# A change to a kernel

A Trainium2 kernel in raw Bass for eight cores. Each change is traced through the code before it is run; then its result is given, and at the end why.

## The kernel

This version passes the check below. Parts that the changes do not touch are left out, as marked.

~~~python
import numpy as np
import collections
import contextlib
import concourse.bass as bass
import concourse.mybir as mybir
from concourse.bass_utils import run_bass_kernel_spmd
F32 = mybir.dt.float32
BF16 = mybir.dt.bfloat16
AF = mybir.ActivationFunctionType
ALU = mybir.AluOpType
AX = mybir.AxisListType
NCORES = 8
T = 4096
G = 8
TC = 512
NCH = T // TC
def sems(nc, st, names):
    return {n: st.enter_context(nc.semaphore(n)) for n in names.split()}
def wait(e, sem, v):
    if v > 0:
        e.wait_ge(sem, v)
def cols(ch):
    return slice(ch * TC, (ch + 1) * TC)
def alloc(nc, st):
    D = {}
    d = lambda n, s, k="ExternalInput": nc.dram_tensor(n, list(s), F32, kind=k).ap()
# ... lines 27 to 45 left out
    def tile(ctx, side, name, shape, dt):
        D[name] = ctx.enter_context(nc.sbuf_tensor(name, list(shape), dt, side=side))
    g = lambda n, s, dt: tile(st, "left", n, s, dt)
    g("xs", [128, G, T], BF16)
    g("xn", [128, G, T], BF16)
    D["pbH"] = [st.enter_context(nc.psum_tensor(f"pbH{j}", [128, 1024], F32)) for j in range(4)]
# ... lines 52 to 89 left out
    with contextlib.ExitStack() as s2:
        p = lambda n, s, dt: tile(s2, "right", n, s, dt)
        p("wr_b", [128, 2, G, 1024], BF16)
# ... lines 93 to 105 left out
    with contextlib.ExitStack() as s2:
        p = lambda n, s, dt: tile(s2, "right", n, s, dt)
        p("wqk_b", [128, G, 512], BF16)
        p("wv_b", [128, G, 256], BF16)
        p("wo_b", [128, 2, 1024], BF16)
        p("kaug", [65, 4, 2048], BF16)
        p("qaug", [65, 4, 512], BF16)
        p("vaug", [128, 16, 4, 65], BF16)
        p("sexp", [128, 2, 1024], BF16)
        p("sqst", [64, 2, 512], BF16)
        p("maxk", [1, 8], F32)
        p("rbrow", [1, 1, 512], F32)
        p("rbs", [64, 1, 512], BF16)
        p("ohb", [128, 2, 4, 512], BF16)
    D.update(sems(nc, st, "fence iot vset prm prmp pset"))
    D["xld"] = [[st.enter_context(nc.semaphore(f"xld{i}_{j}")) for j in range(2)] for i in range(G)]
# ... lines 122 to 128 left out
    D.update(sems(nc, st, "w_qk w_v w_o v_one p_k a_k p_ks a_ks v_ks p_v a_v p_qq a_qq p_qs a_qs v_qs a_qn p_sim a_ex p_av a_ln a_rc p_rb a_rb v_oh p_w v_w o_st"))
    return collections.namedtuple("Kern", D)(**D)
def fence(K, e, n):
    e.drain().then_inc(K.fence, 1)
    e.wait_ge(K.fence, 5 * (n + 1))
def pool_setup(K, e):
    e.iota(K.fstg[:, 0, 0:128], [[1, 128]], channel_multiplier=0, allow_small_or_imprecise_dtypes=True)
    e.iota(K.fstg[:, 1, 0:128], [[0, 128]], channel_multiplier=1, allow_small_or_imprecise_dtypes=True).then_inc(K.iot, 1)
    e.wait_ge(K.vset, 1)
    e.iota(K.fstg[0:4, 0, 0:512], [[1, 4], [0, 128]], channel_multiplier=0, allow_small_or_imprecise_dtypes=True)
    e.iota(K.fstg[0:4, 1, 0:512], [[0, 4], [0, 128]], channel_multiplier=1, allow_small_or_imprecise_dtypes=True).then_inc(K.iot, 1)
    e.dma_start(out=K.cent_b[:], in_=K.centT.rearrange("(kg p) m -> p kg m", p=128)).then_inc(K.prmp, 16)
    e.dma_start(out=K.br_b[:], in_=K.brr[:]).then_inc(K.prmp, 16)
    for g in range(G):
        for h in range(2):
            e.dma_start(out=K.xs[:, g, h * 2048:(h + 1) * 2048],
                        in_=K.xT[g * 128:(g + 1) * 128, h * 2048:(h + 1) * 2048]).then_inc(K.xld[g][h], 16)
def sp_setup(K, e):
    for dst, src in ((K.qnw, K.qnw_pp), (K.ebrow, K.ebias), (K.gstg, K.gamma_pp), (K.bias_sb, K.bias_pp), (K.alpha_t, K.alpha)):
        e.dma_start(out=dst[:], in_=src[:]).then_inc(K.prm, 16)
    e.dma_start(out=K.bstmp[:], in_=K.bs_pp.rearrange("e p g -> p e g")).then_inc(K.prm, 16)
PRM = 16 * 6
# ... lines 151 to 169 left out
def pe_setup(K, e):
    e.wait_ge(K.vset, 2)
    e.wait_ge(K.prm, PRM)
    e.wait_ge(K.prmp, 32)
    e.matmul(out=K.pb[0][0:128, 0:16], lhsT=K.ones_row_f32[:], rhs=K.ebrow[:], start=True, stop=True)
    e.matmul(out=K.pb[1][0:128, 0:1], lhsT=K.ones_row_f32[:], rhs=K.alpha_t[:], start=True, stop=True).then_inc(K.pset, 1)
    e.wait_ge(K.vset, 4)
def act_ln(K, e, k):
    sq, mm, var, rt, row, bc, nrm = K.ln[k]
    lnsq = K.lnsq0 if k == 0 else K.lnsq1
    for ch in range(NCH):
# ... lines 181 to 189 left out
def pe_ln(K, e, k):
    sq, mm, var, rt, row, bc, nrm = K.ln[k]
    lnsq = K.lnsq0 if k == 0 else K.lnsq1
    for ch in range(NCH):
        par = ch % 2
        bA, bB, bR, bM = 4 * par, 4 * par + 1, 4 * par + 2, 4 * par + 3
        wait(e, nrm, ch - 1)
        for g in range(G):
            if k == 0:
                e.wait_ge(K.xld[g][ch // 4], 16)
            e.matmul(out=K.pb[bA][0:1, :], lhsT=K.ones_col_bf[:, 0:1], rhs=K.xs[:, g, cols(ch)], start=(g == 0), stop=(g == G - 1))
            e.wait_ge(sq, ch * G + g + 1)
            e.matmul(out=K.pb[bB][0:1, :], lhsT=K.ones_col_bf[:, 0:1], rhs=lnsq[:, par, :], start=(g == 0), stop=(g == G - 1)).then_inc(mm, 1)
        e.wait_ge(row, ch + 1)
        e.matmul(out=K.pb[bR][:], lhsT=K.ones_row_f32[:], rhs=K.srow[:, 3, :], start=True, stop=True)
        e.matmul(out=K.pb[bM][:], lhsT=K.ones_row_f32[:], rhs=K.srow[:, 2, :], start=True, stop=True).then_inc(bc, 1)
def dve_ln(K, e, k):
    sq, mm, var, rt, row, bc, nrm = K.ln[k]
    s = K.srow
    for ch in range(NCH):
# ... lines 210 to 220 left out
        e.reciprocal(out=s[:, 3, :], in_=s[:, 2, :])
# ... lines 222 to 230 left out
def pool_l0(K, e):
    for kg in range(G):
        e.dma_start(out=K.wq_b[:, kg, :], in_=K.wqT[kg * 128:(kg + 1) * 128, :]).then_inc(K.wq_in, 16)
    for h in range(4):
        for kg in range(2):
            e.dma_start(out=K.w0_b[:, h, kg, :], in_=K.w0T[h][kg * 128:(kg + 1) * 128, :]).then_inc(K.wff_in, 16)
        for kg in range(2):
            e.dma_start(out=K.w2_b[:, h, kg, :], in_=K.w2T[h][kg * 128:(kg + 1) * 128, :]).then_inc(K.wff_in, 16)
        for kg in range(4):
            e.dma_start(out=K.w1_b[:, h, kg, :], in_=K.w1T[h][kg * 128:(kg + 1) * 128, :]).then_inc(K.wff_in, 16)
# ... lines 241 to 244 left out
    def mostats(ch, mo):
        e.wait_ge(K.a_q, ch * G + mo + 1)
        if mo == 0:
            wait(e, K.a_rt, 2 * ch)
        e.matmul(out=K.pb[2][0:4, :], lhsT=K.ones_col_bf[:], rhs=K.sqq[:, mo % 2, :], start=(mo == 0), stop=(mo == G - 1))
        e.matmul(out=K.pb[3][0:4, :], lhsT=K.selw[:, mo, :], rhs=K.sqq[:, mo % 2, :], start=(mo == 0), stop=(mo == G - 1)).then_inc(K.p_ms, 1)
    def oacc(ch, h, mb):
        n = ch * 16 + h * 4 + mb
        e.wait_ge(K.v_z, n + 1)
        if mb == 0:
            wait(e, K.v_xs, (ch * 4 + h) * 2)
        for ob in range(2):
            i = e.matmul(out=K.pb[7 if ob else 4][:], lhsT=K.w1_b[:, h, mb, ob * 128:(ob + 1) * 128],
                         rhs=K.zst[:, mb % 2, :], start=(mb == 0), stop=(mb == 3))
        i.then_inc(K.p_oz, 1)
    for ch in range(NCH):
# ... lines 261 to 302 left out
    for ch in range(NCH):
# ... lines 304 to 322 left out
    for ch in range(NCH):
        e.wait_ge(K.a_rt, 2 * ch + 1)
        e.reciprocal(out=q[:, 1, :], in_=q[:, 0, :]).then_inc(K.v_r, 1)
# ... lines 326 to 331 left out
        e.reciprocal(out=q[:, 0, :], in_=q[:, 0, :])
# ... lines 333 to 354 left out
        for kg in range(G):
# ... lines 356 to 363 left out
        for ch in range(NCH):
# ... lines 365 to 404 left out
        c0 = K.col1[:, 2 * s:2 * s + 1]
# ... lines 406 to 415 left out
        e.reciprocal(out=c0, in_=c0)
# ... lines 417 to 431 left out
        for ch in range(NCH):
# ... lines 433 to 461 left out
        e.copy(out=K.gT[:, n * 128:(n + 1) * 128], in_=K.pb[2 + n % 2][0:16, 0:128]).then_inc(K.a_gt, 1)
    e.wait_ge(K.a_gt, 32)
    for c in range(64):
        p, ch = c // 8, c % 8
# ... lines 466 to 482 left out
def sp_moe(K, e):
    for m in range(64):
        i, kg, cc = m // 32, m % 32 // 4, m % 4
        wait(e, K.g_st, m - 1)
        e.dma_start(out=K.stg[:, m % 2, :], in_=K.WsT[i][kg * 128:(kg + 1) * 128, cc * 256:(cc + 1) * 256]).then_inc((K.stg0, K.stg1)[m % 2], 16)
def sp_ffn(K, e):
    for n in range(16):
        kg = n % 8
        if n < 8:
            wait(e, K.v_abs, n - 1)
        else:
            wait(e, K.v_abs, min(n - 1, 8))
            wait(e, K.v_f2, n - 9)
        e.dma_start(out=K.wfstg[:, n % 2, :], in_=K.wfT[kg * 128:(kg + 1) * 128, :]).then_inc((K.wf0, K.wf1)[n % 2], 16)
def pe_ffn(K, e):
    nrm = K.ln[1][6]
    e.wait_ge(K.v_abs, 9)
    e.wait_ge(nrm, NCH)
    e.matmul(out=K.pb[0][0:1, 0:1], lhsT=K.ones_col_f32[:], rhs=K.wfabs[:, 8:9], start=True, stop=True).then_inc(K.p_f1, 1)
    e.wait_ge(K.v_f1, 1)
    e.matmul(out=K.pb[1][0:128, 0:1], lhsT=K.ones_row_f32[:], rhs=K.srow[:, 0, 0:1], start=True, stop=True).then_inc(K.p_f1, 1)
    e.wait_ge(K.v_f2, 8)
    for n in range(64):
        ch, ob = n // 8, n % 8
        wait(e, K.v_ff, n - 3)
        for kg in range(G):
            i = e.matmul(out=K.pb[ob % 4 + 2][:], lhsT=K.tern[:, kg, ob * 128:(ob + 1) * 128], rhs=K.xn[:, kg, cols(ch)],
                         start=(kg == 0), stop=(kg == G - 1))
        i.then_inc(K.p_ff, 1)
def dve_ffn(K, e):
    for kg in range(G):
# ... lines 514 to 525 left out
    for kg in range(G):
# ... lines 527 to 533 left out
    for n in range(64):
        ch, ob = n // 8, n % 8
        x = K.xs[:, ob, cols(ch)]
        e.wait_ge(K.p_ff, n + 1)
        e.tensor_scalar(out=K.fstg[:, ob % 2, :], in0=K.pb[ob % 4 + 2][:], scalar1=K.alph_bc[:, 0:1], scalar2=K.bias_sb[:, ob:ob + 1],
                        op0=ALU.mult, op1=ALU.add).then_inc(K.v_ff, 1)
        e.drain()
        e.tensor_tensor(out=x, in0=x, in1=K.fstg[:, ob % 2, :], op=ALU.add)
def act_rms(K, e):
    for ch in range(NCH):
        par = ch % 2
        for g in range(G):
            n = ch * G + g
            wait(e, K.r_mm, n if g else (ch - 2) * G + G)
            e.square(out=K.rmssq[:, par, :], in_=K.xn[:, g, cols(ch)]).then_inc(K.r_sq, 1)
        e.wait_ge(K.r_mm, ch * G + G)
        wait(e, K.r_row, ch)
        e.activation(out=K.srow[:, 0, :], in_=K.pb[4 * par][0:1, :], func=AF.Sqrt).then_inc(K.r_rt, 1)
def pe_rms(K, e):
    wait(e, K.v_ff, 64)
    for ch in range(NCH):
        par = ch % 2
        wait(e, K.r_rt, ch - 1)
        for g in range(G):
            e.wait_ge(K.r_sq, ch * G + g + 1)
            e.matmul(out=K.pb[4 * par][0:1, :], lhsT=K.ones_col_bf[:, 0:1], rhs=K.rmssq[:, par, :], start=(g == 0), stop=(g == G - 1)).then_inc(K.r_mm, 1)
        e.wait_ge(K.r_row, ch + 1)
        wait(e, K.r_nrm, ch - 1)
        e.matmul(out=K.pb[4 * par + 2][:], lhsT=K.ones_row_f32[:], rhs=K.srow[:, 1, :], start=True, stop=True).then_inc(K.r_bc, 1)
def dve_rms(K, e):
    for ch in range(NCH):
# ... lines 565 to 568 left out
        e.reciprocal(out=K.srow[:, 1, :], in_=K.srow[:, 0, :]).then_inc(K.r_row, 1)
# ... lines 570 to 575 left out
def pool_attn(K, e):
    for it in range(8):
        c0 = 256 * (it % 4)
        wait(e, K.p_qq, 16 * it)
        for kg in range(G):
            rows = slice(kg * 128, (kg + 1) * 128)
            e.dma_start(out=K.wqk_b[:, kg, 0:256], in_=K.wqkv[rows, c0:c0 + 256]).then_inc(K.w_qk, 16)
            e.dma_start(out=K.wqk_b[:, kg, 256:512], in_=K.wqkv[rows, 1024 + c0:1024 + c0 + 256]).then_inc(K.w_qk, 16)
            e.dma_start(out=K.wv_b[:, kg, :], in_=K.wqkv[rows, 2048 + c0:2048 + c0 + 256]).then_inc(K.w_v, 16)
        wait(e, K.p_w, 32 * it)
        for kg in range(2):
            e.dma_start(out=K.wo_b[:, kg, :], in_=K.wout[c0 + kg * 128:c0 + (kg + 1) * 128, :]).then_inc(K.w_o, 16)
def pe_attn(K, e):
    def kstats(kq):
        e.wait_ge(K.a_k, kq + 1)
        wait(e, K.a_ks, kq)
        e.matmul(out=K.pb[2][0:1, :], lhsT=K.ones_col_bf[0:64, 0:1], rhs=K.sqst[:, kq % 2, :], start=True, stop=True).then_inc(K.p_ks, 1)
    def qstats(hq):
        e.wait_ge(K.a_qq, hq + 1)
        wait(e, K.a_qs, hq)
        e.matmul(out=K.pb[2][0:1, :], lhsT=K.ones_col_bf[0:64, 0:1], rhs=K.sqst[:, hq % 2, :], start=True, stop=True).then_inc(K.p_qs, 1)
    def sim(hd, icp, pr, s):
        n = ((hd * 2 + icp // 2) * 8 + pr) * 2 + s
        wait(e, K.a_ex, n - 1)
        for half in range(2):
            jb = 2 * pr + half
            i = e.matmul(out=K.pb[6 * s + half][:], lhsT=K.kaug[:, hd % 4, jb * 128:(jb + 1) * 128], rhs=K.qaug[:, icp + s, :],
                         start=True, stop=True)
        i.then_inc(K.p_sim, 1)
    def out_norm(nq):
        e.wait_ge(K.a_rc, nq + 1)
        e.wait_ge(K.a_qs, (nq // 4) * 4 + 4)
        wait(e, K.a_rb, nq)
        e.matmul(out=K.pb[2][0:64, :], lhsT=K.ones_row_f32[0:1, 0:64], rhs=K.rbrow[:, 0, :], start=True, stop=True).then_inc(K.p_rb, 1)
    e.wait_ge(K.v_one, 1)
    for it in range(8):
        b = it // 4
        e.wait_ge(K.w_qk, 256 * (it + 1))
        e.wait_ge(K.w_v, 128 * (it + 1))
        wait(e, K.v_w, 32 * it)
        for jc in range(4):
            cs = slice(b * 2048 + jc * TC, b * 2048 + (jc + 1) * TC)
            for h in range(4):
                kq = it * 16 + jc * 4 + h
                wait(e, K.a_k, kq - 1)
                for kg in range(G):
                    i = e.matmul(out=K.pb[h % 2][0:64, :], lhsT=K.wqk_b[:, kg, 256 + 64 * h:320 + 64 * h], rhs=K.xn[:, kg, cs],
                                 start=(kg == 0), stop=(kg == G - 1))
                i.then_inc(K.p_k, 1)
                if h:
                    kstats(kq - 1)
            kstats(it * 16 + jc * 4 + 3)
            for t in range(4):
                jb = jc * 4 + t
                nv = it * 16 + jb
                wait(e, K.a_v, nv - 1)
                for kg in range(G):
                    i = e.matmul(out=K.pb[3 + t % 2][0:128, 0:256], lhsT=K.xn[:, kg, b * 2048 + jb * 128:b * 2048 + (jb + 1) * 128],
                                 rhs=K.wv_b[:, kg, :], start=(kg == 0), stop=(kg == G - 1))
                i.then_inc(K.p_v, 1)
        e.wait_ge(K.a_v, 16 * it + 16)
        e.wait_ge(K.a_ks, 16 * it + 16)
        for h in range(4):
            hd = it * 4 + h
            for ic in range(4):
                hq = hd * 4 + ic
                wait(e, K.a_qq, hq - 1)
                wait(e, K.v_oh, hd * 4)
                for kg in range(G):
                    i = e.matmul(out=K.pb[3 + ic % 2][0:64, :], lhsT=K.wqk_b[:, kg, 64 * h:64 * h + 64],
                                 rhs=K.xn[:, kg, b * 2048 + ic * TC:b * 2048 + (ic + 1) * TC], start=(kg == 0), stop=(kg == G - 1))
                i.then_inc(K.p_qq, 1)
                if ic:
                    qstats(hq - 1)
            qstats(hd * 4 + 3)
            for icp in (0, 2):
                e.wait_ge(K.a_qn, hd * 4 + icp + 2)
                sim(hd, icp, 0, 0)
                sim(hd, icp, 0, 1)
                wait(e, K.v_oh, hd * 4 + icp)
                for pr in range(8):
                    for s in range(2):
                        n = ((hd * 2 + icp // 2) * 8 + pr) * 2 + s
                        if pr < 7:
                            sim(hd, icp, pr + 1, s)
                        e.wait_ge(K.a_ex, n + 1)
                        for half in range(2):
                            jb = 2 * pr + half
                            i = e.matmul(out=K.pb[3 + s][0:65, :], lhsT=K.vaug[:, jb, h, :], rhs=K.sexp[:, s, half * 512:half * 512 + 512],
                                         start=(jb == 0), stop=(jb == 15))
                        i.then_inc(K.p_av, 1)
                out_norm(hd * 4 + icp)
                out_norm(hd * 4 + icp + 1)
        e.wait_ge(K.w_o, 32 * (it + 1))
        e.wait_ge(K.v_oh, 16 * it + 16)
        for n in range(32):
            ic, ob = n // 8, n % 8
            wait(e, K.v_w, it * 32 + n - 1)
            for kg in range(2):
                i = e.matmul(out=K.pb[2 if n % 2 == 0 else 5][:], lhsT=K.wo_b[:, kg, ob * 128:(ob + 1) * 128], rhs=K.ohb[:, kg, ic, :],
                             start=(kg == 0), stop=(kg == 1))
            i.then_inc(K.p_w, 1)
def act_attn(K, e):
    def kstats(kq):
        e.wait_ge(K.p_ks, kq + 1)
        wait(e, K.v_ks, kq)
        wait(e, K.v_qs, (kq // 16) * 16)
        e.activation(out=K.srow[:, 3, :], in_=K.pb[2][0:1, :], func=AF.Sqrt).then_inc(K.a_ks, 1)
    def qstats(hq):
        e.wait_ge(K.p_qs, hq + 1)
        e.wait_ge(K.v_ks, (hq // 16) * 16 + 16)
        wait(e, K.v_qs, hq)
        e.activation(out=K.srow[:, 3, :], in_=K.pb[2][0:1, :], func=AF.Sqrt).then_inc(K.a_qs, 1)
        e.wait_ge(K.v_qs, hq + 1)
        wait(e, K.p_sim, (hq // 4) * 32)
        e.copy(out=K.qaug[64:65, hq % 4, :], in_=K.srow[:, 2, :]).then_inc(K.a_qn, 1)
    def out_norm(nq):
        e.wait_ge(K.p_av, (nq // 2) * 16 + 16)
        e.activation(out=K.srow[:, 1, :], in_=K.pb[3 + nq % 2][64:65, :], func=AF.Ln, scale=1099511627776.0).then_inc(K.a_ln, 1)
        wait(e, K.p_rb, nq)
        e.wait_ge(K.a_ln, nq + 1)
        e.activation(out=K.rbrow[:, 0, :], in_=K.srow[:, 1, :], func=AF.Exp, bias=K.cbias[0:1, 2:3], scale=-1.0).then_inc(K.a_rc, 1)
        e.wait_ge(K.p_rb, nq + 1)
        wait(e, K.v_oh, nq)
        e.copy(out=K.rbs[:, 0, :], in_=K.pb[2][0:64, :]).then_inc(K.a_rb, 1)
    for it in range(8):
        for jc in range(4):
            for h in range(4):
                kq = it * 16 + jc * 4 + h
                e.wait_ge(K.p_k, kq + 1)
                wait(e, K.p_sim, it * 128)
                e.copy(out=K.kaug[0:64, h, jc * TC:(jc + 1) * TC], in_=K.pb[h % 2][0:64, :])
                wait(e, K.p_ks, kq - 1)
                e.square(out=K.sqst[:, h % 2, :], in_=K.pb[h % 2][0:64, :]).then_inc(K.a_k, 1)
                if h:
                    kstats(kq - 1)
            kstats(it * 16 + jc * 4 + 3)
            for t in range(4):
                jb = jc * 4 + t
                e.wait_ge(K.p_v, it * 16 + jb + 1)
                wait(e, K.p_av, it * 128)
                for h in range(4):
                    i = e.copy(out=K.vaug[:, jb, h, 0:64], in_=K.pb[3 + t % 2][0:128, 64 * h:64 * h + 64])
                i.then_inc(K.a_v, 1)
        for h in range(4):
            hd = it * 4 + h
            for ic in range(4):
                hq = hd * 4 + ic
                e.wait_ge(K.p_qq, hq + 1)
                wait(e, K.p_sim, hd * 32)
                e.activation(out=K.qaug[0:64, ic, :], in_=K.pb[3 + ic % 2][0:64, :], func=AF.Copy, bias=0.0, scale=0.125)
                wait(e, K.p_qs, hq - 1)
                e.activation(out=K.sqst[:, ic % 2, :], in_=K.pb[3 + ic % 2][0:64, :], func=AF.Square, scale=0.125).then_inc(K.a_qq, 1)
                if ic:
                    qstats(hq - 1)
            qstats(hd * 4 + 3)
            for icp in (0, 2):
                for pr in range(8):
                    for s in range(2):
                        n = ((hd * 2 + icp // 2) * 8 + pr) * 2 + s
                        e.wait_ge(K.p_sim, n + 1)
                        wait(e, K.p_av, n - 1)
                        e.activation(out=K.sexp[:, s, :], in_=K.pbH[3 * s][:, 0:1024], func=AF.Exp).then_inc(K.a_ex, 1)
                out_norm(hd * 4 + icp)
                out_norm(hd * 4 + icp + 1)
def dve_attn(K, e):
    e.memset(K.kaug[64:65, :, :], 1.0)
    e.memset(K.vaug[:, :, :, 64:65], 1.0).then_inc(K.v_one, 1)
    for it in range(8):
        for jc in range(4):
            for h in range(4):
                kq = it * 16 + jc * 4 + h
                e.wait_ge(K.a_ks, kq + 1)
                e.drain()
                e.tensor_reduce(out=K.maxk[:, 4:5], in_=K.srow[:, 3, :], axis=AX.X, op=ALU.max).then_inc(K.v_ks, 1)
                e.drain()
                if jc == 0:
                    e.tensor_copy(out=K.maxk[:, h:h + 1], in_=K.maxk[:, 4:5])
                else:
                    e.tensor_tensor(out=K.maxk[:, h:h + 1], in0=K.maxk[:, h:h + 1], in1=K.maxk[:, 4:5], op=ALU.max)
        e.drain()
        for h in range(4):
            hd = it * 4 + h
            for ic in range(4):
                hq = hd * 4 + ic
                e.wait_ge(K.a_qs, hq + 1)
                wait(e, K.a_qn, hq)
                e.tensor_scalar(out=K.srow[:, 2, :], in0=K.srow[:, 3, :], scalar1=K.maxk[:, h:h + 1], scalar2=-1.0,
                                op0=ALU.mult, op1=ALU.mult).then_inc(K.v_qs, 1)
            for ic in range(4):
                nq = hd * 4 + ic
                e.wait_ge(K.a_rb, nq + 1)
                wait(e, K.p_w, it * 32)
                e.tensor_tensor(out=K.ohb[64 * (h % 2):64 * (h % 2) + 64, h // 2, ic, :], in0=K.pb[3 + ic % 2][0:64, :],
                                in1=K.rbs[:, 0, :], op=ALU.mult).then_inc(K.v_oh, 1)
        for n in range(32):
            ic, ob = n // 8, n % 8
            x = K.xs[:, ob, (it // 4) * 2048 + ic * TC:(it // 4) * 2048 + (ic + 1) * TC]
            e.wait_ge(K.p_w, it * 32 + n + 1)
            e.tensor_tensor(out=x, in0=x, in1=K.pb[2 if n % 2 == 0 else 5][:], op=ALU.add).then_inc(K.v_w, 1)
def pool_store(K, e):
    for half in range(2):
        e.wait_ge(K.v_w, 128 * (half + 1))
        for g in range(G):
            e.dma_start(out=K.out[g * 128:(g + 1) * 128, half * 2048:(half + 1) * 2048],
                        in_=K.xs[:, g, half * 2048:(half + 1) * 2048]).then_inc(K.o_st, 16)
    e.wait_ge(K.o_st, 16 * 16)
def pe_program(K, e):
    pe_setup(K, e)
    pe_ln(K, e, 0)
    pe_l0(K, e)
    fence(K, e, 0)
    pe_moe(K, e)
    fence(K, e, 1)
    pe_ln(K, e, 1)
    pe_ffn(K, e)
    pe_rms(K, e)
    fence(K, e, 2)
    pe_attn(K, e)
# ... lines 795 to 807 left out
def act_program(K, e):
    e.wait_ge(K.vset, 4)
    act_ln(K, e, 0)
    act_l0(K, e)
    fence(K, e, 0)
    act_moe(K, e)
    fence(K, e, 1)
    act_ln(K, e, 1)
    act_rms(K, e)
    fence(K, e, 2)
    act_attn(K, e)
def pool_program(K, e):
    pool_setup(K, e)
    pool_l0(K, e)
    fence(K, e, 0)
    pool_moe(K, e)
    fence(K, e, 1)
    fence(K, e, 2)
    pool_attn(K, e)
    pool_store(K, e)
def sp_program(K, e):
    sp_setup(K, e)
    fence(K, e, 0)
    sp_moe(K, e)
    fence(K, e, 1)
    sp_ffn(K, e)
    fence(K, e, 2)
def build_nc():
    nc = bass.Bass("TRN2", target_bir_lowering=False)
    with contextlib.ExitStack() as st:
        K = alloc(nc, st)
        with nc.Block() as block:
            block.tensor(lambda e: pe_program(K, e))
            block.vector(lambda e: dve_program(K, e))
            block.scalar(lambda e: act_program(K, e))
            block.gpsimd(lambda e: pool_program(K, e))
            block.sync(lambda e: sp_program(K, e))
    return nc
def _prep_weights(inp):
    C = np.ascontiguousarray
# ... lines 848 to 881 left out
~~~

## The check

Each version is built for the chip and then run in the instruction-level simulator with its race detector on. The run must end, and the outputs must be finite and agree with the reference within bounds. A version can fail by a data race, a semaphore race, a deadlock, NaN or inf, wrong values, a read of memory that it has not written, or a refusal by the build. The simulator fills memory that was never written with NaN and refuses most reads of bytes that still belong to an earlier tile. The race detector takes semaphore waits and drains, with what follows from them, as order. Queue order serves between TensorE's matmuls and transposes, except in the row-tile case below; on another engine it does not order a compute instruction's write after an earlier compute instruction's read, whatever the distance. It also counts as data races, when nothing orders them, two engines on one PSUM bank and 32-partition quadrant, reads included; two matmuls from different row tiles of one tiling mode into one bank and quadrant; and two Pool instructions in which different Q7 cores both read or both write the same 16 partitions, the cores being counted from each operand's start partition. A wait on an engine's compute instruction covers its earlier compute instructions. Most reads of SBUF or PSUM bytes last written under another tensor's name are refused, padding included.

## Change 1, to the kernel above

~~~diff
--- before.py
+++ after.py
@@ -43,10 +43,11 @@
     D["alpha"] = d("alpha", [1, 1])
     D["bias_pp"] = d("bias_pp", [128, 8])
     D["out"] = d("out", [1024, T], "ExternalOutput")
+    D["xsd"] = nc.dram_tensor("xsd", [1024, T], BF16, kind="Internal").ap()
+    D["ohd"] = nc.dram_tensor("ohd", [8, 128, G, TC], BF16, kind="Internal").ap()
     def tile(ctx, side, name, shape, dt):
         D[name] = ctx.enter_context(nc.sbuf_tensor(name, list(shape), dt, side=side))
     g = lambda n, s, dt: tile(st, "left", n, s, dt)
-    g("xs", [128, G, T], BF16)
     g("xn", [128, G, T], BF16)
     D["pbH"] = [st.enter_context(nc.psum_tensor(f"pbH{j}", [128, 1024], F32)) for j in range(4)]
     D["pb"] = [D["pbH"][i // 2][:, (i % 2) * 512:(i % 2) * 512 + 512] for i in range(8)]
@@ -89,6 +90,7 @@
         p("zst", [128, 2, 512], BF16)
     with contextlib.ExitStack() as s2:
         p = lambda n, s, dt: tile(s2, "right", n, s, dt)
+        p("xs", [128, G, T], BF16)
         p("wr_b", [128, 2, G, 1024], BF16)
         p("stg", [128, 2, 256], F32)
         p("gT", [16, T], BF16)
@@ -105,18 +107,24 @@
         p("rmssq", [128, 2, 512], BF16)
     with contextlib.ExitStack() as s2:
         p = lambda n, s, dt: tile(s2, "right", n, s, dt)
-        p("wqk_b", [128, G, 512], BF16)
-        p("wv_b", [128, G, 256], BF16)
-        p("wo_b", [128, 2, 1024], BF16)
-        p("kaug", [65, 4, 2048], BF16)
-        p("qaug", [65, 4, 512], BF16)
-        p("vaug", [128, 16, 4, 65], BF16)
-        p("sexp", [128, 2, 1024], BF16)
-        p("sqst", [64, 2, 512], BF16)
-        p("maxk", [1, 8], F32)
-        p("rbrow", [1, 1, 512], F32)
-        p("rbs", [64, 1, 512], BF16)
-        p("ohb", [128, 2, 4, 512], BF16)
+        p("wqk_b", [128, 2, G, 256], BF16)
+        p("wv_b", [128, 2, G, 256], BF16)
+        p("wo_b", [128, G, 1024], BF16)
+        p("kx", [128, 2, 2, 2048], BF16)
+        p("qx", [128, 2, 2, 2048], BF16)
+        p("va", [128, 2, 16, 2, 192], BF16)
+        p("sexp", [128, 3, 1024], BF16)
+        p("sqs", [128, 2, 512], BF16)
+        p("mxc", [128, 2, 8], F32)
+        p("kmx", [128, 1], F32)
+        p("lnc", [128, 4], F32)
+        p("cbr", [128, 2, 8], F32)
+        p("ebs", [128, 2, 8], F32)
+        p("oh", [128, 4, 512], BF16)
+        p("ohl", [128, 2, G, 512], BF16)
+        p("xr", [128, 2, 512], BF16)
+        p("xo", [128, 4, 512], F32)
+        p("pairsel", [128, 128], BF16)
     D.update(sems(nc, st, "fence iot vset prm prmp pset"))
     D["xld"] = [[st.enter_context(nc.semaphore(f"xld{i}_{j}")) for j in range(2)] for i in range(G)]
     D["ln"] = []
@@ -126,7 +134,9 @@
     D.update(sems(nc, st, "p_s p_t v_g1 v_g2 a_e a_gt gr0 gr1 p_gb v_gb v_su p_su0 p_ob v_add wr0 wr1 stg0 stg1 g_st"))
     D.update(sems(nc, st, "wf0 wf1 v_abs p_f1 v_f1 p_f2 v_f2 p_ff v_ff v_fx"))
     D.update(sems(nc, st, "r_sq r_mm r_rt r_row r_bc r_nrm"))
-    D.update(sems(nc, st, "w_qk w_v w_o v_one p_k a_k p_ks a_ks v_ks p_v a_v p_qq a_qq p_qs a_qs v_qs a_qn p_sim a_ex p_av a_ln a_rc p_rb a_rb v_oh p_w v_w o_st"))
+    D.update(sems(nc, st, "x_st w_o v_one p_fill v_fill p_sim a_ex p_av v_oh v_sq v_prod a_lnc a_cb"))
+    for n, k in (("w_qk", 2), ("w_v", 2), ("kx_sw", 2), ("qx_sw", 2), ("ohl_in", 2), ("oh_st", 4), ("xr_in", 2), ("xo_st", 4)):
+        D[n] = [st.enter_context(nc.semaphore(f"{n}{j}")) for j in range(k)]
     return collections.namedtuple("Kern", D)(**D)
 def fence(K, e, n):
     e.drain().then_inc(K.fence, 1)
@@ -494,6 +504,10 @@
             wait(e, K.v_abs, min(n - 1, 8))
             wait(e, K.v_f2, n - 9)
         e.dma_start(out=K.wfstg[:, n % 2, :], in_=K.wfT[kg * 128:(kg + 1) * 128, :]).then_inc((K.wf0, K.wf1)[n % 2], 16)
+    for ch in range(NCH):
+        e.wait_ge(K.v_fx, 8 * ch + 8)
+        e.dma_start(out=K.xsd[:, cols(ch)].rearrange("(g p) t -> p g t", p=128), in_=K.xs[:, :, cols(ch)]).then_inc(K.x_st, 16)
+    e.wait_ge(K.x_st, 16 * NCH)
 def pe_ffn(K, e):
     nrm = K.ln[1][6]
     e.wait_ge(K.v_abs, 9)
@@ -538,7 +552,7 @@
         e.tensor_scalar(out=K.fstg[:, ob % 2, :], in0=K.pb[ob % 4 + 2][:], scalar1=K.alph_bc[:, 0:1], scalar2=K.bias_sb[:, ob:ob + 1],
                         op0=ALU.mult, op1=ALU.add).then_inc(K.v_ff, 1)
         e.drain()
-        e.tensor_tensor(out=x, in0=x, in1=K.fstg[:, ob % 2, :], op=ALU.add)
+        e.tensor_tensor(out=x, in0=x, in1=K.fstg[:, ob % 2, :], op=ALU.add).then_inc(K.v_fx, 1)
 def act_rms(K, e):
     for ch in range(NCH):
         par = ch % 2
@@ -573,213 +587,287 @@
             x = K.xn[:, g, cols(ch)]
             i = e.scalar_tensor_tensor(out=x, in0=x, scalar=K.gp[:, g:g + 1], in1=K.pb[4 * (ch % 2) + 2][:], op0=ALU.mult, op1=ALU.mult)
         i.then_inc(K.r_nrm, 1)
+NU = 16
+def window(u):
+    fl = []
+    if u < NU - 1:
+        w = u + 1
+        v = [("v", u // 2 + 1, j) for j in range(8 * (u % 2), 8 * (u % 2) + 8)] if u // 2 + 1 < NU // 2 else []
+        fl += [("k", w, 0), ("k", w, 1), ("sk", w, 0), ("k", w, 2), ("sk", w, 1), ("k", w, 3), ("sk", w, 2), ("q", w, 0), ("sk", w, 3),
+               ("q", w, 1), ("sq", w, 0), ("q", w, 2), ("sq", w, 1), ("q", w, 3), ("sq", w, 2)] + v[0:2] + [("sq", w, 3)] + v[2:]
+    if u >= 8:
+        fl += [("o", 0, (u - 8) // 2, ob) for ob in range(4 * (u % 2), 4 * (u % 2) + 4)]
+    cost = {"k": 8, "q": 8, "sk": 1, "sq": 1, "v": 4, "o": 8}
+    total = sum(cost[f[0]] for f in fl)
+    units = [[] for _ in range(8)]
+    done = 0
+    for f in fl:
+        units[min(6 if u < NU - 1 else 2, done * 8 // total)].append(f)
+        done += cost[f[0]]
+    if u < NU - 1:
+        units[7].append(("b", u + 1))
+    else:
+        for c, at in ((0, 3), (1, 5)):
+            units[at] += [("o", 1, c, ob) for ob in range(4)]
+            units[at + 1] += [("o", 1, c, ob) for ob in range(4, 8)]
+        units[7] += [("o", 1, 2, ob) for ob in range(4)]
+    return units
+FIRST = [("v", 0, j) for j in range(16)] + [("k", 0, 0), ("k", 0, 1), ("sk", 0, 0), ("k", 0, 2), ("sk", 0, 1), ("k", 0, 3), ("sk", 0, 2),
+         ("q", 0, 0), ("sk", 0, 3), ("q", 0, 1), ("sq", 0, 0), ("q", 0, 2), ("sq", 0, 1), ("q", 0, 3), ("sq", 0, 2), ("sq", 0, 3), ("b", 0)]
+BESIDE = [units for u in range(NU) for units in window(u)]
+LAST = [("o", 1, 2, ob) for ob in range(4, 8)] + [("o", 1, 3, ob) for ob in range(8)]
+NFILL = {f: i for i, f in enumerate(FIRST + [f for unit in BESIDE for f in unit] + LAST)}
+NSTAT = {f: i for i, f in enumerate(f for f in NFILL if f[0] in ("sk", "sq"))}
+STATS = list(NSTAT)
+NOUT = {f: i for i, f in enumerate(f for f in NFILL if f[0] == "o")}
+OUTS = list(NOUT)
 def pool_attn(K, e):
-    for it in range(8):
-        c0 = 256 * (it % 4)
-        wait(e, K.p_qq, 16 * it)
-        for kg in range(G):
-            rows = slice(kg * 128, (kg + 1) * 128)
-            e.dma_start(out=K.wqk_b[:, kg, 0:256], in_=K.wqkv[rows, c0:c0 + 256]).then_inc(K.w_qk, 16)
-            e.dma_start(out=K.wqk_b[:, kg, 256:512], in_=K.wqkv[rows, 1024 + c0:1024 + c0 + 256]).then_inc(K.w_qk, 16)
-            e.dma_start(out=K.wv_b[:, kg, :], in_=K.wqkv[rows, 2048 + c0:2048 + c0 + 256]).then_inc(K.w_v, 16)
-        wait(e, K.p_w, 32 * it)
-        for kg in range(2):
-            e.dma_start(out=K.wo_b[:, kg, :], in_=K.wout[c0 + kg * 128:c0 + (kg + 1) * 128, :]).then_inc(K.w_o, 16)
+    def weights(u):
+        c0 = 128 * (u % 8)
+        if u >= 2:
+            e.wait_ge(K.p_fill, NFILL["q", u - 2, 3] + 1)
+        for i in range(2):
+            e.dma_start(out=K.wqk_b[:, u % 2, :, i * 128:(i + 1) * 128],
+                        in_=K.wqkv[:, i * 1024 + c0:i * 1024 + c0 + 128].rearrange("(kg p) m -> p kg m", p=128)).then_inc(K.w_qk[u % 2], 16)
+    def values(g):
+        c0 = 2048 + 256 * (g % 4)
+        if g >= 2:
+            e.wait_ge(K.p_fill, NFILL["v", g - 2, 15] + 1)
+        e.dma_start(out=K.wv_b[:, g % 2, :, :], in_=K.wqkv[:, c0:c0 + 256].rearrange("(kg p) m -> p kg m", p=128)).then_inc(K.w_v[g % 2], 16)
+    def old(i):
+        _, b, c, ob = OUTS[i]
+        if i >= 2:
+            e.wait_ge(K.v_fill, NFILL[OUTS[i - 2]] + 1)
+        e.dma_start(out=K.xr[:, i % 2, :], in_=K.xsd[ob * 128:(ob + 1) * 128, b * 2048 + c * TC:b * 2048 + (c + 1) * TC]).then_inc(K.xr_in[i % 2], 16)
+    values(0)
+    weights(0)
+    values(1)
+    weights(1)
+    e.dma_start(out=K.wo_b[:], in_=K.wout.rearrange("(kg p) m -> p kg m", p=128)).then_inc(K.w_o, 16)
+    for i in range(2):
+        old(i)
+    for n in range(8 * NU + 1):
+        u = n // 8
+        if n % 8 == 0 and u + 2 < NU:
+            weights(u + 2)
+            if u % 2 == 0 and u // 2 + 2 < NU // 2:
+                values(u // 2 + 2)
+        for f in (BESIDE[n] if n < 8 * NU else LAST):
+            if f[0] == "o":
+                _, b, c, ob = f
+                i = NOUT[f]
+                e.wait_ge(K.v_fill, NFILL[f] + 1)
+                e.dma_start(out=K.out[ob * 128:(ob + 1) * 128, b * 2048 + c * TC:b * 2048 + (c + 1) * TC], in_=K.xo[:, i % 4, :]).then_inc(K.xo_st[i % 4], 16)
+                if i + 2 < len(NOUT):
+                    old(i + 2)
+    for i in range(4):
+        e.wait_ge(K.xo_st[i], 16 * (len(NOUT) // 4))
+def sp_attn(K, e):
+    def swap(x, sem, u, f):
+        e.wait_ge(K.v_fill, NFILL[f] + 1)
+        e.dma_start(out=x[64:128, u % 2, 1, :], in_=x[0:64, u % 2, 0, :]).then_inc(sem[u % 2], 16)
+        e.dma_start(out=x[0:64, u % 2, 1, :], in_=x[64:128, u % 2, 0, :]).then_inc(sem[u % 2], 16)
+    def swaps(fills):
+        for f in fills:
+            if f[0] == "k" and f[2] == 3:
+                swap(K.kx, K.kx_sw, f[1], f)
+            if f[0] == "q" and f[2] == 3:
+                swap(K.qx, K.qx_sw, f[1], f)
+    def heads(fills):
+        for f in fills:
+            if f[0] == "o" and f[3] == 0:
+                _, b, c, _ob = f
+                i = b * 4 + c
+                e.wait_ge(K.oh_st[c], 16 * 8 * (b + 1))
+                if i >= 2:
+                    e.wait_ge(K.p_fill, NFILL["o", (i - 2) // 4, (i - 2) % 4, 7] + 1)
+                e.dma_start(out=K.ohl[:, i % 2, :, :], in_=K.ohd[b * 4 + c]).then_inc(K.ohl_in[i % 2], 16)
+    swaps(FIRST)
+    for n in range(8 * NU + 1):
+        if n and n % 2 == 0:
+            u, c = (n - 1) // 8, ((n - 1) // 2) % 4
+            e.wait_ge(K.v_oh, n)
+            e.dma_start(out=K.ohd[(u // 8) * 4 + c][:, u % 8, :], in_=K.oh[:, c, :]).then_inc(K.oh_st[c], 16)
+        if n < 8 * NU:
+            swaps(BESIDE[n])
+        heads(BESIDE[n + 1] if n + 1 < 8 * NU else [])
+    heads(LAST)
 def pe_attn(K, e):
-    def kstats(kq):
-        e.wait_ge(K.a_k, kq + 1)
-        wait(e, K.a_ks, kq)
-        e.matmul(out=K.pb[2][0:1, :], lhsT=K.ones_col_bf[0:64, 0:1], rhs=K.sqst[:, kq % 2, :], start=True, stop=True).then_inc(K.p_ks, 1)
-    def qstats(hq):
-        e.wait_ge(K.a_qq, hq + 1)
-        wait(e, K.a_qs, hq)
-        e.matmul(out=K.pb[2][0:1, :], lhsT=K.ones_col_bf[0:64, 0:1], rhs=K.sqst[:, hq % 2, :], start=True, stop=True).then_inc(K.p_qs, 1)
-    def sim(hd, icp, pr, s):
-        n = ((hd * 2 + icp // 2) * 8 + pr) * 2 + s
-        wait(e, K.a_ex, n - 1)
+    def fill(f):
+        i = NFILL[f]
+        bank = K.pb[6 + i % 2]
+        wait(e, K.v_fill, i - 1)
+        if f[0] in ("k", "q"):
+            _, u, c = f
+            m0 = 128 if f[0] == "k" else 0
+            e.wait_ge(K.w_qk[u % 2], 32 * (u // 2 + 1))
+            for kg in range(G):
+                m = e.matmul(out=bank[:], lhsT=K.wqk_b[:, u % 2, kg, m0:m0 + 128], rhs=K.xn[:, kg, (u // 8) * 2048 + c * TC:(u // 8) * 2048 + (c + 1) * TC],
+                             start=(kg == 0), stop=(kg == G - 1))
+                if kg < G - 1:
+                    yield
+        elif f[0] in ("sk", "sq"):
+            e.wait_ge(K.v_sq, NSTAT[f] + 1)
+            m = e.matmul(out=bank[:], lhsT=K.pairsel[:], rhs=K.sqs[:, NSTAT[f] % 2, :], start=True, stop=True)
+        elif f[0] == "b":
+            e.wait_ge(K.a_cb, f[1] + 1)
+            m = e.matmul(out=bank[:, 0:8], lhsT=K.fstg[:, 1, 0:128], rhs=K.cbr[:, f[1] % 2, :], start=True, stop=True)
+        elif f[0] == "v":
+            _, g, j = f
+            e.wait_ge(K.w_v[g % 2], 16 * (g // 2 + 1))
+            for kg in range(G):
+                m = e.matmul(out=bank[:, 0:256], lhsT=K.xn[:, kg, (g // 4) * 2048 + j * 128:(g // 4) * 2048 + (j + 1) * 128], rhs=K.wv_b[:, g % 2, kg, :],
+                             start=(kg == 0), stop=(kg == G - 1))
+                if kg < G - 1:
+                    yield
+        else:
+            _, b, c, ob = f
+            e.wait_ge(K.w_o, 16)
+            e.wait_ge(K.ohl_in[(b * 4 + c) % 2], 16 * ((b * 4 + c) // 2 + 1))
+            for kg in range(G):
+                m = e.matmul(out=bank[:], lhsT=K.wo_b[:, kg, ob * 128:(ob + 1) * 128], rhs=K.ohl[:, (b * 4 + c) % 2, kg, :],
+                             start=(kg == 0), stop=(kg == G - 1))
+                if kg < G - 1:
+                    yield
+        m.then_inc(K.p_fill, 1)
+        yield
+    def every(fills):
+        for f in fills:
+            yield from fill(f)
+    def sim(t):
+        n, s = t // 8, t % 8
+        u, c, h = n // 8, (n // 2) % 4, n % 2
+        if n % 8 == 0 and s == 0:
+            e.wait_ge(K.kx_sw[u % 2], 32 * (u // 2 + 1))
+            e.wait_ge(K.qx_sw[u % 2], 32 * (u // 2 + 1))
+        wait(e, K.a_ex, t - 1)
         for half in range(2):
-            jb = 2 * pr + half
-            i = e.matmul(out=K.pb[6 * s + half][:], lhsT=K.kaug[:, hd % 4, jb * 128:(jb + 1) * 128], rhs=K.qaug[:, icp + s, :],
-                         start=True, stop=True)
-        i.then_inc(K.p_sim, 1)
-    def out_norm(nq):
-        e.wait_ge(K.a_rc, nq + 1)
-        e.wait_ge(K.a_qs, (nq // 4) * 4 + 4)
-        wait(e, K.a_rb, nq)
-        e.matmul(out=K.pb[2][0:64, :], lhsT=K.ones_row_f32[0:1, 0:64], rhs=K.rbrow[:, 0, :], start=True, stop=True).then_inc(K.p_rb, 1)
+            rows = slice(64 * half, 64 * half + 64)
+            lay = (h + half) % 2
+            jb = 2 * s + half
+            m = e.matmul(out=K.pb[2 * (t % 2) + half][:], lhsT=K.kx[rows, u % 2, lay, jb * 128:(jb + 1) * 128],
+                         rhs=K.qx[rows, u % 2, lay, c * TC:(c + 1) * TC], start=True, stop=True)
+        m.then_inc(K.p_sim, 1)
+    def av(t):
+        n, s = t // 8, t % 8
+        u, h = n // 8, n % 2
+        if s == 0:
+            wait(e, K.v_oh, n - 1)
+        e.wait_ge(K.a_ex, t + 1)
+        for half in range(2):
+            jb = 2 * s + half
+            m = e.matmul(out=K.pb[4 + n % 2][:], lhsT=K.va[:, (u // 2) % 2, jb, u % 2, 64 * h:64 * h + 128], rhs=K.sexp[:, t % 3, half * 512:half * 512 + 512],
+                         start=(jb == 0), stop=(jb == 15))
+        m.then_inc(K.p_av, 1)
     e.wait_ge(K.v_one, 1)
-    for it in range(8):
-        b = it // 4
-        e.wait_ge(K.w_qk, 256 * (it + 1))
-        e.wait_ge(K.w_v, 128 * (it + 1))
-        wait(e, K.v_w, 32 * it)
-        for jc in range(4):
-            cs = slice(b * 2048 + jc * TC, b * 2048 + (jc + 1) * TC)
-            for h in range(4):
-                kq = it * 16 + jc * 4 + h
-                wait(e, K.a_k, kq - 1)
-                for kg in range(G):
-                    i = e.matmul(out=K.pb[h % 2][0:64, :], lhsT=K.wqk_b[:, kg, 256 + 64 * h:320 + 64 * h], rhs=K.xn[:, kg, cs],
-                                 start=(kg == 0), stop=(kg == G - 1))
-                i.then_inc(K.p_k, 1)
-                if h:
-                    kstats(kq - 1)
-            kstats(it * 16 + jc * 4 + 3)
-            for t in range(4):
-                jb = jc * 4 + t
-                nv = it * 16 + jb
-                wait(e, K.a_v, nv - 1)
-                for kg in range(G):
-                    i = e.matmul(out=K.pb[3 + t % 2][0:128, 0:256], lhsT=K.xn[:, kg, b * 2048 + jb * 128:b * 2048 + (jb + 1) * 128],
-                                 rhs=K.wv_b[:, kg, :], start=(kg == 0), stop=(kg == G - 1))
-                i.then_inc(K.p_v, 1)
-        e.wait_ge(K.a_v, 16 * it + 16)
-        e.wait_ge(K.a_ks, 16 * it + 16)
-        for h in range(4):
-            hd = it * 4 + h
-            for ic in range(4):
-                hq = hd * 4 + ic
-                wait(e, K.a_qq, hq - 1)
-                wait(e, K.v_oh, hd * 4)
-                for kg in range(G):
-                    i = e.matmul(out=K.pb[3 + ic % 2][0:64, :], lhsT=K.wqk_b[:, kg, 64 * h:64 * h + 64],
-                                 rhs=K.xn[:, kg, b * 2048 + ic * TC:b * 2048 + (ic + 1) * TC], start=(kg == 0), stop=(kg == G - 1))
-                i.then_inc(K.p_qq, 1)
-                if ic:
-                    qstats(hq - 1)
-            qstats(hd * 4 + 3)
-            for icp in (0, 2):
-                e.wait_ge(K.a_qn, hd * 4 + icp + 2)
-                sim(hd, icp, 0, 0)
-                sim(hd, icp, 0, 1)
-                wait(e, K.v_oh, hd * 4 + icp)
-                for pr in range(8):
-                    for s in range(2):
-                        n = ((hd * 2 + icp // 2) * 8 + pr) * 2 + s
-                        if pr < 7:
-                            sim(hd, icp, pr + 1, s)
-                        e.wait_ge(K.a_ex, n + 1)
-                        for half in range(2):
-                            jb = 2 * pr + half
-                            i = e.matmul(out=K.pb[3 + s][0:65, :], lhsT=K.vaug[:, jb, h, :], rhs=K.sexp[:, s, half * 512:half * 512 + 512],
-                                         start=(jb == 0), stop=(jb == 15))
-                        i.then_inc(K.p_av, 1)
-                out_norm(hd * 4 + icp)
-                out_norm(hd * 4 + icp + 1)
-        e.wait_ge(K.w_o, 32 * (it + 1))
-        e.wait_ge(K.v_oh, 16 * it + 16)
-        for n in range(32):
-            ic, ob = n // 8, n % 8
-            wait(e, K.v_w, it * 32 + n - 1)
-            for kg in range(2):
-                i = e.matmul(out=K.pb[2 if n % 2 == 0 else 5][:], lhsT=K.wo_b[:, kg, ob * 128:(ob + 1) * 128], rhs=K.ohb[:, kg, ic, :],
-                             start=(kg == 0), stop=(kg == 1))
-            i.then_inc(K.p_w, 1)
+    for _ in every(FIRST):
+        pass
+    sim(0)
+    for n in range(8 * NU):
+        count = sum(8 if f[0] in ("k", "q", "v", "o") else 1 for f in BESIDE[n])
+        beside = every(BESIDE[n])
+        for s in range(8):
+            t = n * 8 + s
+            if t + 1 < 64 * NU:
+                sim(t + 1)
+            for _ in range(count * (s + 1) // 8 - count * s // 8):
+                next(beside, None)
+            av(t)
+        for _ in beside:
+            pass
+    for _ in every(LAST):
+        pass
 def act_attn(K, e):
-    def kstats(kq):
-        e.wait_ge(K.p_ks, kq + 1)
-        wait(e, K.v_ks, kq)
-        wait(e, K.v_qs, (kq // 16) * 16)
-        e.activation(out=K.srow[:, 3, :], in_=K.pb[2][0:1, :], func=AF.Sqrt).then_inc(K.a_ks, 1)
-    def qstats(hq):
-        e.wait_ge(K.p_qs, hq + 1)
-        e.wait_ge(K.v_ks, (hq // 16) * 16 + 16)
-        wait(e, K.v_qs, hq)
-        e.activation(out=K.srow[:, 3, :], in_=K.pb[2][0:1, :], func=AF.Sqrt).then_inc(K.a_qs, 1)
-        e.wait_ge(K.v_qs, hq + 1)
-        wait(e, K.p_sim, (hq // 4) * 32)
-        e.copy(out=K.qaug[64:65, hq % 4, :], in_=K.srow[:, 2, :]).then_inc(K.a_qn, 1)
-    def out_norm(nq):
-        e.wait_ge(K.p_av, (nq // 2) * 16 + 16)
-        e.activation(out=K.srow[:, 1, :], in_=K.pb[3 + nq % 2][64:65, :], func=AF.Ln, scale=1099511627776.0).then_inc(K.a_ln, 1)
-        wait(e, K.p_rb, nq)
-        e.wait_ge(K.a_ln, nq + 1)
-        e.activation(out=K.rbrow[:, 0, :], in_=K.srow[:, 1, :], func=AF.Exp, bias=K.cbias[0:1, 2:3], scale=-1.0).then_inc(K.a_rc, 1)
-        e.wait_ge(K.p_rb, nq + 1)
-        wait(e, K.v_oh, nq)
-        e.copy(out=K.rbs[:, 0, :], in_=K.pb[2][0:64, :]).then_inc(K.a_rb, 1)
-    for it in range(8):
-        for jc in range(4):
-            for h in range(4):
-                kq = it * 16 + jc * 4 + h
-                e.wait_ge(K.p_k, kq + 1)
-                wait(e, K.p_sim, it * 128)
-                e.copy(out=K.kaug[0:64, h, jc * TC:(jc + 1) * TC], in_=K.pb[h % 2][0:64, :])
-                wait(e, K.p_ks, kq - 1)
-                e.square(out=K.sqst[:, h % 2, :], in_=K.pb[h % 2][0:64, :]).then_inc(K.a_k, 1)
-                if h:
-                    kstats(kq - 1)
-            kstats(it * 16 + jc * 4 + 3)
-            for t in range(4):
-                jb = jc * 4 + t
-                e.wait_ge(K.p_v, it * 16 + jb + 1)
-                wait(e, K.p_av, it * 128)
-                for h in range(4):
-                    i = e.copy(out=K.vaug[:, jb, h, 0:64], in_=K.pb[3 + t % 2][0:128, 64 * h:64 * h + 64])
-                i.then_inc(K.a_v, 1)
-        for h in range(4):
-            hd = it * 4 + h
-            for ic in range(4):
-                hq = hd * 4 + ic
-                e.wait_ge(K.p_qq, hq + 1)
-                wait(e, K.p_sim, hd * 32)
-                e.activation(out=K.qaug[0:64, ic, :], in_=K.pb[3 + ic % 2][0:64, :], func=AF.Copy, bias=0.0, scale=0.125)
-                wait(e, K.p_qs, hq - 1)
-                e.activation(out=K.sqst[:, ic % 2, :], in_=K.pb[3 + ic % 2][0:64, :], func=AF.Square, scale=0.125).then_inc(K.a_qq, 1)
-                if ic:
-                    qstats(hq - 1)
-            qstats(hd * 4 + 3)
-            for icp in (0, 2):
-                for pr in range(8):
-                    for s in range(2):
-                        n = ((hd * 2 + icp // 2) * 8 + pr) * 2 + s
-                        e.wait_ge(K.p_sim, n + 1)
-                        wait(e, K.p_av, n - 1)
-                        e.activation(out=K.sexp[:, s, :], in_=K.pbH[3 * s][:, 0:1024], func=AF.Exp).then_inc(K.a_ex, 1)
-                out_norm(hd * 4 + icp)
-                out_norm(hd * 4 + icp + 1)
+    def bias(u):
+        e.wait_ge(K.v_prod, u + 1)
+        e.activation(out=K.lnc[:, 0:4], in_=K.mxc[:, u % 2, 0:4], func=AF.Ln).then_inc(K.a_lnc, 1)
+        e.wait_ge(K.a_lnc, u + 1)
+        if u >= 2:
+            e.wait_ge(K.p_fill, NFILL["b", u - 2] + 1)
+        e.activation(out=K.cbr[0:1, u % 2, 0:4], in_=K.lnc[0:1, 0:4], func=AF.Exp, scale=0.5)
+        e.activation(out=K.cbr[64:65, u % 2, 4:8], in_=K.lnc[64:65, 0:4], func=AF.Exp, scale=0.5).then_inc(K.a_cb, 1)
+    e.wait_ge(K.v_one, 1)
+    bias(0)
+    for t in range(64 * NU):
+        n = t // 8
+        u, c, h = n // 8, (n // 2) % 4, n % 2
+        if t % 64 == 0:
+            e.wait_ge(K.v_fill, NFILL["b", u] + 1)
+        if t % 64 == 56 and u + 1 < NU:
+            bias(u + 1)
+        e.wait_ge(K.p_sim, t + 1)
+        wait(e, K.p_av, t - 2)
+        e.activation(out=K.sexp[:, t % 3, :], in_=K.pbH[t % 2][:, 0:1024], func=AF.Exp, bias=K.ebs[:, u % 2, 4 * h + c:4 * h + c + 1]).then_inc(K.a_ex, 1)
 def dve_attn(K, e):
-    e.memset(K.kaug[64:65, :, :], 1.0)
-    e.memset(K.vaug[:, :, :, 64:65], 1.0).then_inc(K.v_one, 1)
-    for it in range(8):
-        for jc in range(4):
-            for h in range(4):
-                kq = it * 16 + jc * 4 + h
-                e.wait_ge(K.a_ks, kq + 1)
+    def evict(f):
+        i = NFILL[f]
+        bank = K.pb[6 + i % 2]
+        e.wait_ge(K.p_fill, i + 1)
+        if f[0] in ("k", "q"):
+            _, u, c = f
+            x = (K.kx if f[0] == "k" else K.qx)[:, u % 2, 0, c * TC:(c + 1) * TC]
+            j = NSTAT["s" + f[0], u, c]
+            wait(e, K.p_sim, 64 * (u - 1))
+            if f[0] == "k":
+                e.tensor_copy(out=x, in_=bank[:]).then_inc(K.v_fill, 1)
+            else:
+                e.tensor_scalar(out=x, in0=bank[:], scalar1=0.125, scalar2=None, op0=ALU.mult).then_inc(K.v_fill, 1)
+            if j >= 2:
+                e.wait_ge(K.p_fill, NFILL[STATS[j - 2]] + 1)
+            e.drain()
+            e.tensor_tensor(out=K.sqs[:, j % 2, :], in0=x, in1=x, op=ALU.mult).then_inc(K.v_sq, 1)
+        elif f[0] in ("sk", "sq"):
+            _, u, c = f
+            at = c + (4 if f[0] == "sk" else 0)
+            if f[0] == "sk" and c == 0 and u >= 2:
+                e.wait_ge(K.a_lnc, u - 1)
+            e.tensor_reduce(out=K.mxc[:, u % 2, at:at + 1], in_=bank[:], axis=AX.X, op=ALU.max).then_inc(K.v_fill, 1)
+            if f[0] == "sq" and c == 3:
                 e.drain()
-                e.tensor_reduce(out=K.maxk[:, 4:5], in_=K.srow[:, 3, :], axis=AX.X, op=ALU.max).then_inc(K.v_ks, 1)
+                e.tensor_reduce(out=K.kmx[:], in_=K.mxc[:, u % 2, 4:8], axis=AX.X, op=ALU.max)
                 e.drain()
-                if jc == 0:
-                    e.tensor_copy(out=K.maxk[:, h:h + 1], in_=K.maxk[:, 4:5])
-                else:
-                    e.tensor_tensor(out=K.maxk[:, h:h + 1], in0=K.maxk[:, h:h + 1], in1=K.maxk[:, 4:5], op=ALU.max)
-        e.drain()
-        for h in range(4):
-            hd = it * 4 + h
-            for ic in range(4):
-                hq = hd * 4 + ic
-                e.wait_ge(K.a_qs, hq + 1)
-                wait(e, K.a_qn, hq)
-                e.tensor_scalar(out=K.srow[:, 2, :], in0=K.srow[:, 3, :], scalar1=K.maxk[:, h:h + 1], scalar2=-1.0,
-                                op0=ALU.mult, op1=ALU.mult).then_inc(K.v_qs, 1)
-            for ic in range(4):
-                nq = hd * 4 + ic
-                e.wait_ge(K.a_rb, nq + 1)
-                wait(e, K.p_w, it * 32)
-                e.tensor_tensor(out=K.ohb[64 * (h % 2):64 * (h % 2) + 64, h // 2, ic, :], in0=K.pb[3 + ic % 2][0:64, :],
-                                in1=K.rbs[:, 0, :], op=ALU.mult).then_inc(K.v_oh, 1)
-        for n in range(32):
-            ic, ob = n // 8, n % 8
-            x = K.xs[:, ob, (it // 4) * 2048 + ic * TC:(it // 4) * 2048 + (ic + 1) * TC]
-            e.wait_ge(K.p_w, it * 32 + n + 1)
-            e.tensor_tensor(out=x, in0=x, in1=K.pb[2 if n % 2 == 0 else 5][:], op=ALU.add).then_inc(K.v_w, 1)
-def pool_store(K, e):
-    for half in range(2):
-        e.wait_ge(K.v_w, 128 * (half + 1))
-        for g in range(G):
-            e.dma_start(out=K.out[g * 128:(g + 1) * 128, half * 2048:(half + 1) * 2048],
-                        in_=K.xs[:, g, half * 2048:(half + 1) * 2048]).then_inc(K.o_st, 16)
-    e.wait_ge(K.o_st, 16 * 16)
+                e.tensor_scalar(out=K.kmx[:], in0=K.kmx[:], scalar1=1.03, scalar2=None, op0=ALU.mult)
+                e.drain()
+                e.tensor_scalar(out=K.mxc[:, u % 2, 0:4], in0=K.mxc[:, u % 2, 0:4], scalar1=K.kmx[:], scalar2=1e-30, op0=ALU.mult,
+                                op1=ALU.add).then_inc(K.v_prod, 1)
+        elif f[0] == "b":
+            wait(e, K.a_ex, 64 * (f[1] - 1))
+            e.tensor_scalar(out=K.ebs[:, f[1] % 2, :], in0=bank[:, 0:8], scalar1=-1.0, scalar2=None, op0=ALU.mult).then_inc(K.v_fill, 1)
+        elif f[0] == "v":
+            _, g, j = f
+            wait(e, K.p_av, 64 * (2 * g - 2))
+            e.tensor_copy(out=K.va[:, g % 2, j].rearrange("p r (a c) -> p r a c", a=3)[:, :, 0:3:2, :],
+                          in_=bank[:, 0:256].rearrange("p (r a c) -> p r a c", r=2, a=2)).then_inc(K.v_fill, 1)
+        else:
+            i = NOUT[f]
+            e.wait_ge(K.xr_in[i % 2], 16 * (i // 2 + 1))
+            wait(e, K.xo_st[i % 4], 16 * (i // 4))
+            e.tensor_tensor(out=K.xo[:, i % 4, :], in0=K.xr[:, i % 2, :], in1=bank[:], op=ALU.add).then_inc(K.v_fill, 1)
+    def norm(n):
+        u, c, h = n // 8, (n // 2) % 4, n % 2
+        o, z = slice(64 * h, 64 * h + 64), slice(64 - 64 * h, 128 - 64 * h)
+        e.wait_ge(K.p_av, 8 * (n + 1))
+        e.reciprocal(out=K.fstg[o, 0, :], in_=K.pb[4 + n % 2][z, :])
+        e.drain()
+        wait(e, K.oh_st[c], 16 * u)
+        e.tensor_tensor(out=K.oh[o, c, :], in0=K.pb[4 + n % 2][o, :], in1=K.fstg[o, 0, :], op=ALU.mult).then_inc(K.v_oh, 1)
+    e.memset(K.fstg[:, 1, 0:128], 1.0)
+    e.memset(K.pairsel[:], 0.0)
+    e.memset(K.cbr[:], 0.0)
+    e.memset(K.va[:, :, :, :, 64:128], 1.0)
+    e.drain()
+    e.memset(K.pairsel[0:64, 0:64], 1.0)
+    e.memset(K.pairsel[64:128, 64:128], 1.0).then_inc(K.v_one, 1)
+    for f in FIRST:
+        evict(f)
+    for n in range(8 * NU):
+        if n:
+            norm(n - 1)
+        for f in BESIDE[n]:
+            evict(f)
+    norm(8 * NU - 1)
+    for f in LAST:
+        evict(f)
 def pe_program(K, e):
     pe_setup(K, e)
     pe_ln(K, e, 0)
@@ -824,7 +912,6 @@
     fence(K, e, 1)
     fence(K, e, 2)
     pool_attn(K, e)
-    pool_store(K, e)
 def sp_program(K, e):
     sp_setup(K, e)
     fence(K, e, 0)
@@ -832,6 +919,7 @@
     fence(K, e, 1)
     sp_ffn(K, e)
     fence(K, e, 2)
+    sp_attn(K, e)
 def build_nc():
     nc = bass.Bass("TRN2", target_bir_lowering=False)
     with contextlib.ExitStack() as st:
~~~

### Trace

1. Hunks in order.
 - `alloc`: adds Internal DRAM `xsd` and `ohd`. `xs` leaves the `st`/"left" group.
 - `xs` (8*4096*2 = 65536 bytes per partition) becomes the first tile of the right-side block that holds `wr_b`.
 - The attention block gets new tiles (`kx`, `qx`, `va`, `sexp` x3, `oh`, `ohl`, `xr`, `xo` and others).
 - New semaphores: `p_fill`, `v_fill`, `v_sq` and others, with per-slot lists.
 - `sp_ffn`: stores `xs` to `xsd` on `v_fx`, waits `x_st`. `dve_ffn`: the add increments `v_fx`.
 - Attention is rewritten around `window`, `FIRST`, `BESIDE`, `LAST`. Fills use banks 6/7, sims 0-3, av 4/5.
 - `pool_store` is removed; `sp_attn` is added.

2. PSUM fill slots. `fill` takes `K.pb[6 + i % 2]` after `wait(e, K.v_fill, i - 1)`. Fill 0 and fill 1 wait for nothing, and fill 2 waits for 1, the eviction of fill 0. `evict` runs in the same FIRST/BESIDE/LAST order, and each branch increments `v_fill` once, on the instruction that reads the bank. In the "o" branch `i = NOUT[f]` is rebound after `bank` is taken. Closed.

3. Do sims collide across row tiles? Half 0 uses rows 0:64 and bank 0 or 2; half 1 uses rows 64:128 and bank 1 or 3. A bank never sees two row tiles. Sim t waits `a_ex` >= t-1, so exp t-2 has left `pbH[t % 2]`. `lay = (h + half) % 2` gives h=0: layout 0 then 1; h=1: layout 1 then 0. After the swaps these are the right head rows. Closed by the indices.

4. Swap DMAs and reuse. `evict` of k for unit u waits `p_sim` 64*(u-1), that is, every sim of unit u-2. `swap` waits `v_fill`, and sim at unit start waits `kx_sw`/`qx_sw` 32*(u//2+1): u=0 gives 32, u=2 gives 64, u=15 gives 256. The next pair on one semaphore is issued only after a sim that already waited for the former pair. No early fill of the count.

5. Statistics. The fill order is k0,k1,sk0,k2,sk1,k3,sk2,q0,sk3. The product of k2 has j=2 and waits for `p_fill` of sk0, which precedes k2. `v_sq` increments in STATS order. `bias(1)` on ACT at t=56 waits `v_prod` 2. The sq3 eviction is in a BESIDE list of index at most 6, while PE holds ("b",1) for index 7, so the chain advances. `lnc` is rewritten on ACT after an earlier ACT read; between them `a_cb` -> PE "b" -> `p_fill` -> DVE -> `v_fill` is awaited at t%64==0. Ordered.

6. av and norm. `va[..., 64*h:64*h+128]`: h=0 is values then ones, h=1 is ones then values; `o` and `z` match. All 128 rows are written. `norm(n-1)` waits `p_av` 8n, and av for n waits `v_oh` n-1. `fstg[o, 0]` is reused two norms later, with the drain of the norm between. `oh` waits `oh_st[c]` 16*u. The one-filled `fstg[:, 1, 0:128]`, `pairsel` and `cbr` precede `v_one`, which PE and ACT await.

7. Last trips on SP. Store n=122 has u=15, c=0; then the head load for ("o",1,0) in BESIDE[123] waits `oh_st[0]` 256, which is 16 stores. n=128 stores c=3, then `heads(LAST)` loads i=7 after `p_fill` of ("o",1,1,7). PE waits `ohl_in[1]` 64, four loads. NOUT has 32+32 = 64 entries; `xo_st` ends at 256 each. No deadlock seen.

8. `xsd`: SP waits `v_fx` 8*ch+8 and then `x_st` 128 before fence 2; Pool reads after fence 2. Other uses of `v_fx` could only be in omitted lines of `dve_ffn` and elsewhere; not guessed at.

9. The move of `xs`. Who touches `xs` before the block it now lives in? `pool_setup` issues 16 DMAs into `K.xs` at kernel start, and `pe_ln(K, e, 0)` reads `K.xs` in the first phase; `v_xs` shows l0 working on it as well. The new home is `with contextlib.ExitStack() as s2:` opened after the block that ends with `p("zst", ...)`. That earlier block sits at the same indentation, so its stack closes before `xs` is allocated and its bytes are free for reuse. The printed definitions of `p` are `tile(s2, "right", ...)`. The earlier block's own definition line is left out; `zst` is made by a call to `p` and shows it is a scoped block of this form.

10. Does the overlap reach live bytes? `xs` is first on the right and covers the outermost 64 KiB there. The l0 block's tiles, `zst` for certain and plausibly `wq_b`, `w0_b`, `w1_b`, `w2_b`, begin at that same edge if its `p` uses the same side. Before the change `xs` was on the left for the whole kernel, so no l0 tile could share it.

11. What orders the two users? `pool_setup` ends with the `xs` DMAs, incrementing `xld`, with no wait by Pool. `pool_l0` then starts with `e.dma_start(out=K.wq_b[:, kg, :], ...)`, again with no printed wait. The Trainium skill's DMA page states that two DMAs on one engine or queue are not ordered and that only the completion semaphore orders them. So a weight load and an `xs` load into the same bytes are two unordered writes. The loads of `w0_b`, `w1_b`, `w2_b` likewise meet reads of `xs` by PE and ACT in ln 0. A read of `xs` bytes last written under a weight's name would also be refused, but that needs the weight to land first and a reader to reach those bytes later.

12. Space in attention: 8+8+16+16+16+24+6+2+4+16+2+8 = 126 KiB plus small tiles, plus `xn` 64 = 190 KiB. The remaining left tiles are partly unseen, so no total can be formed.

13. Weighing. The rewritten attention closes on its waits. The relocated `xs` shares bytes with the l0 tiles while both are live, and the first conflict met is between unordered DMA writes near kernel start. The foreign-name read ranks after that. The only doubt is the unseen side of the l0 block. The expectation is a reported data race in the first phase.

Verdict before the run: it fails with a data race (chance of passing: 14 in 100).

### Result

The version passed the check. It also gave the right result on a Trainium2 chip.

## Why change 1 passed

A near version deadlocked:

~~~text
DeadlockException: Deadlock detected!
simulate(): machine quiescent with 5 timeline(s) still parked — deadlock:
  Core 0: SP waits for an instruction of its own.
  Core 0: SP is stuck at I-38075 (EventSemaphore, just before kernel.py:684): oh_st3 (Sem216) is 240 and must be >= 256. SP I-38079 (DMACopy, kernel.py:690) would add 16, but comes 4 instructions after this wait, on the same engine.
  Core 0: DVE is stuck at I-32186 (EventSemaphore, just before kernel.py:845): p_fill (Sem193) is 456 and must be >= 457. PE I-24167 (Matmult, kernel.py:728) would add 1, but comes 8 instructions after I-24159, where PE is stuck; 7 more instructions would add to it.
[cut]
~~~

From that version to this one:

~~~diff
--- before.py
+++ after.py
@@ -691,6 +691,6 @@
         if n < 8 * NU:
             swaps(BESIDE[n])
-        heads(BESIDE[n + 1] if n + 1 < 8 * NU else LAST if n + 1 == 8 * NU else [])
-    heads([f for f in LAST if f == ("o", 1, 3, 0)])
+        heads(BESIDE[n + 1] if n + 1 < 8 * NU else [])
+    heads(LAST)
 def pe_attn(K, e):
     def fill(f):
~~~

The place most easily broken is the last head load in `sp_attn`. SP runs its queue in program order, and `heads` waits for `oh_st` counts that SP's own stores supply.

For `("o", 1, 3, 0)` the wait is `16 * 8 * (b + 1)`, that is 256 on `oh_st[3]`. The sixteenth store with c=3 is issued at n=128. Here n=127 calls `heads([])`, n=128 stores, and `heads(LAST)` follows the loop. The other late loads also fit: stores at n=122, 124 and 126 come just before the heads of `BESIDE[123]`, `BESIDE[125]` and `BESIDE[127]`.

The near version passed `LAST` to `heads` at n=127, before that store. Its run shows it: `oh_st3` is 240 where 256 is needed, and SP I-38079, four instructions later, would add the missing 16. PE is then likely held at `ohl_in` before the eight matmuls of that fill. The fills number 272 + 128 + 64 = 464, and this one has index 456, so DVE waits for 457 with seven increments left after it.

The rule comes from the code and the message: a wait cannot be met by an increment queued behind it on the same engine. The `xs` bytes needed after the attention block reuses them are saved by `x_st` and `xsd`.

The trace in hindsight. Steps 11 and 13 went wrong, and with them the verdict; step 9 reads the printed lines correctly. Step 10 said only that the l0 tiles "begin at that same edge if its `p` uses the same side", but step 11 dropped that condition and step 13 turned it into "The relocated `xs` shares bytes with the l0 tiles". The side of the l0 block is not printed. The printed code shows only `"right"` for the later blocks and that `xs` left the left group, so an overlap could not be established and the point should have stayed open. The clean run implies that no l0 tile takes `xs` bytes while both are live, since the check would report the race or refuse the read; where those tiles lie remains unprinted.

The passing version therefore does not have the fault forecast. Step 7 had the deciding order right: store at n=128, then `heads(LAST)`. It did not weigh this as the riskiest point. The recounts hold: 126 KiB in step 12, 64 outputs, and `ohl_in[1]` at 64.

To carry over. When one queue both stores pieces and waits for their total before a reload, place the last reload against the last store by hand at the loop's final trips. An overlap that depends on an allocation side not printed is an open question, not a finding.
